# A change to a kernel

A Trainium2 kernel in raw Bass. Each change is traced through the code before it is run; then its result is given, and at the end why.

## The inputs

From the reference program:

~~~python
kernel_name = 'mk_xattn_ffn_d1_seqx_r8_6baa46'
~~~

The reference program's inputs, by name, type and shape:

~~~text
x: float32 [8, 256, 128]
ctx_1024: float32 [8, 256, 128]
L0_xattn_Wq: float32 [128, 128]
L0_xattn_bq: float32 [128]
L0_xattn_Wk: float32 [128, 128]
L0_xattn_bk: float32 [128]
L0_xattn_Wv: float32 [128, 128]
L0_xattn_bv: float32 [128]
L0_xattn_Wo: float32 [128, 128]
L0_xattn_bo: float32 [128]
L0_ffn_Wr: float32 [128, 8]
L0_ffn_br: float32 [8]
L0_ffn_W1: float32 [8, 128, 256]
L0_ffn_b1: float32 [8, 256]
L0_ffn_W2: float32 [8, 256, 128]
L0_ffn_b2: float32 [8, 128]
~~~

## The kernel

This version passes the check below. Parts that the changes do not touch are left out, as marked.

~~~python
import concourse.bass as bass
from concourse import mybir
from contextlib import ExitStack
F32 = mybir.dt.float32
F32R = mybir.dt.float32r
U32 = mybir.dt.uint32
ALU = mybir.AluOpType
ACT = mybir.ActivationFunctionType
AX = mybir.AxisListType
B, S, D = 8, 256, 128
H, DK = 16, 8
E, DF = 8, 256
P = 128
NT = S // P
TILES = E * DF // P
HG = 8
SHIFT_ROW = 4 * DK
EPS = 1e-5
EXP_SCALE = float(DK) ** -0.5
P_BUFS = 8
G_BUFS = 8
W2_LAG = 4
SLOTS = 16
LAG_A, LAG_M, LAG_B, LAG_C, LAG_D = 0, 1, 2, 3, 4
STEPS = B + LAG_D
MISC = {"heads": 1, "ctxT": 2, "wo": 3, "inT": 5, "x2T": 6, "router": 7, "qk": 8, "cwT": 10,
        "shift0": 11, "v": 12}
LN1_STATS, LN1_OUT, LN2_OUT, QK_LO = 2, 4, 5, 9
VALUES = {5: (0, 0), 7: (0, 1), 8: (1, 0), 9: (1, 1), 12: (2, 0), 13: (2, 1)}
MISC_LAG = {"shift1": LAG_M, "heads": LAG_C, "ctxT": LAG_C, "wo": LAG_C, "inT": LAG_A, "qk": LAG_A,
            "x2T": LAG_C, "router": LAG_C, "v": LAG_M, "shift0": LAG_M, "cwT": LAG_C}
BIAS2_SLOT = 8
SETUP_STEP = 1
LOADS_QK, LOADS_V, LOADS_W2, LOADS_TAIL = 4, 2, 3, 4
PARTS_DMAS = 8
ROUTE_CHAIN = 8
class Batch:
    def __init__(self, t, c):
        self.t, self.c = t, c
        self.n = 2 * t + c
        self.par = c % 2
    def back(self, lag):
        return Batch(self.t, self.c - lag)
    def live(self):
        return not isinstance(self.n, int) or 0 <= self.n < B
def stack_dmas(n):
    return PARTS_DMAS * n + (max(n - 2, 0) if isinstance(n, int) else n - 2)
def m_turn(n):
    return 3 if isinstance(n, int) and n + LAG_M < LAG_D else 1
def head_of(n):
    g, j, c = n // HG, n // 4 % 2, n % 4
    return g * HG + c * 2 + j
def wait_alone(eng, semaphore, value):
    if not isinstance(value, int):
        value = eng.to_reg(value)
        eng.wait_ge(semaphore, 1)
    eng.wait_ge(semaphore, value)
def steps(eng, one_step):
    first, last = LAG_D, B
    for c in range(first):
        one_step(Batch(0, c))
    with eng.Fori(first // 2, last // 2) as t:
        one_step(Batch(t, 0))
        one_step(Batch(t, 1))
    for c in range(last, STEPS):
        one_step(Batch(0, c))
def xattn_moe(nc, x, ctx_in, Wq, bq, Wk, bk, Wv, bv, Wo, bo, Wr, br, W1, b1, W2, b2, out):
    es = ExitStack()
    with es:
        def sb(name, shape, dt=F32):
            return es.enter_context(nc.sbuf_tensor(name, shape, dt))
        def ps(name, shape):
            return es.enter_context(nc.psum_tensor(name, shape, F32))
        def sem(name):
            return es.enter_context(nc.semaphore(name))
        x_all = sb("x_all", [P, B * NT, D])
        c_cur = sb("c_cur", [P, 2, NT, D])
        xn = sb("xn", [P, 2, NT, D])
        inT = sb("inT", [P, 2, 2, S])
        q_hi = sb("q_hi", [P, 2, S], F32R)
        q_lo = sb("q_lo", [P, 2, S], F32R)
        k_hi = sb("k_hi", [P, 2, S], F32R)
        k_lo = sb("k_lo", [P, 2, S], F32R)
        Qs = [sb(f"Qs{n}", [P, H, S], F32R) for n in range(2)]
        Ks = [sb(f"Ks{n}", [P, H, S], F32R) for n in range(2)]
        v_pad = sb("v_pad", [P, 2, NT, H, 32])
        negm = sb("negm", [P, 2, NT, H])
# ... lines 88 to 96 left out
        mv = sb("mv", [P, 2, NT, 2])
        rstd = sb("rstd", [P, 2, NT])
        var_eps = sb("var_eps", [P, 2, NT])
        x2n = sb("x2n", [P, NT, D])
# ... lines 101 to 117 left out
        g_t = sb("g_t", [P, G_BUFS, S])
# ... lines 119 to 128 left out
        wv = sb("wv", [P, D])
        wo = sb("wo", [P, D])
        wr = sb("wr", [P, E])
        bq_c = sb("bq_c", [P, 1])
        bk_c = sb("bk_c", [P, 1])
        bv_b = sb("bv_b", [P, 1, D])
        bo_b = sb("bo_b", [P, 1, D])
        br_b = sb("br_b", [P, 1, E])
        w1_hi = sb("w1_hi", [P, TILES, P], F32R)
        w1_lo = sb("w1_lo", [P, TILES, P], F32R)
        w2_hi = sb("w2_hi", [P, TILES, P], F32R)
        w2_lo = sb("w2_lo", [P, TILES, P], F32R)
        w1_in, w2_in = (cw_b[:, n, :, :].rearrange("p e s -> p (e s)").rearrange("p (n d) -> p n d", d=P)
                        for n in range(2))
        b1_in = sb("b1_in", [P, TILES])
        b1_neg = sb("b1_neg", [P, TILES])
        b1_cols = sb("b1_cols", [P, TILES, E])
        b2_in = sb("b2_in", [E, D])
        bias2 = sb("bias2", [E, D])
        s_bank = [ps(f"s_bank{n}", [P, NT, S]) for n in range(2)]
        m_bank = ps("m_bank", [P, NT, S])
        o_bank = ps("o_bank", [P, 2, S])
        z_bank = [ps(f"z_bank{n}", [P, 512]) for n in range(2)]
        y_bank = ps("y_bank", [P, 512])
        misc = ps("misc", [P, 512])
        cw_dram = nc.dram_tensor("cw_scratch", (2, E, S), F32, kind="Internal").ap()
# ... lines 155 to 158 left out
        wv_loaded = sem("wv_loaded")
        wtail_loaded = sem("wtail_loaded")
        w1_loaded = sem("w1_loaded")
        w2_loaded = sem("w2_loaded")
        const_ready = sem("const_ready")
        ident_step = sem("ident_step")
        w_hi_ready = sem("w_hi_ready")
        w_lo_ready = sem("w_lo_ready")
        q_rows_ready = sem("q_rows_ready")
        k_zero = sem("k_zero")
        k_rows_ready = sem("k_rows_ready")
# ... lines 170 to 172 left out
        b1_cols_ready = sem("b1_cols_ready")
        bias2_ready = sem("bias2_ready")
        setup_bias2 = sem("setup_bias2")
# ... lines 176 to 178 left out
        rstd_ready = [sem("ln1_rstd_ready"), sem("ln2_rstd_ready")]
        xn_ready = sem("xn_ready")
        xbo_ready = sem("xbo_ready")
        inT_ps = sem("inT_ps")
        inT_ready = sem("inT_ready")
        qk_ps = sem("qk_ps")
        qk_hi_ready = sem("qk_hi_ready")
        qk_lo_ready = sem("qk_lo_ready")
        v_ps = sem("v_ps")
        v_ready = sem("v_ready")
        stacked = [sem("stacked0"), sem("stacked1")]
        m_ready = sem("m_ready")
        negm_ready = sem("negm_ready")
# ... lines 192 to 207 left out
        x2n_ready = sem("x2n_ready")
# ... lines 209 to 222 left out
        g_ready = sem("g_ready")
# ... lines 224 to 231 left out
        def m_scores(b, h):
            if m_turn(b.n) == 1:
                return m_bank[:, :, :]
            n = (H * b.n + h) % m_turn(b.n)
            return m_bank[:, :, :] if n == 0 else z_bank[n - 1][:, :].rearrange("p (t s) -> p t s", t=NT)
        @block.sync
        def _(sp):
            sp.dma_start(x_all[:, 0:NT, :], x[:, 0:NT, :]).then_inc(x0_loaded, 16)
            sp.dma_start(c_cur[:, 0, :, :], ctx_in[:, 0:NT, :]).then_inc(c_loaded, 16)
            sp.dma_start(wq[:, :], Wq).then_inc(wqk_loaded, 16)
            sp.dma_start(wk[:, :], Wk).then_inc(wqk_loaded, 16)
            sp.dma_start(bq_c[:, :], bq).then_inc(wqk_loaded, 16)
            sp.dma_start(bk_c[:, :], bk).then_inc(wqk_loaded, 16)
            sp.dma_start(x_all[:, NT:, :], x[:, NT:, :]).then_inc(x_loaded, 16)
            def later_loads():
                sp.dma_start(wv[:, :], Wv).then_inc(wv_loaded, 16)
                sp.dma_start(bv_b[:, 0, :], bv.broadcast_to([P, D])).then_inc(wv_loaded, 16)
                sp.dma_start(bo_b[:, 0, :], bo.broadcast_to([P, D])).then_inc(wtail_loaded, 16)
                sp.dma_start(br_b[:, 0, :], br.broadcast_to([P, E])).then_inc(wtail_loaded, 16)
                sp.dma_start(wo[:, :], Wo).then_inc(wtail_loaded, 16)
                sp.dma_start(wr[:, :], Wr).then_inc(wtail_loaded, 16)
                sp.dma_start(w1_in, W1).then_inc(w1_loaded, 16)
                sp.dma_start(w2_in, W2).then_inc(w2_loaded, 16)
                sp.dma_start(b1_in[:, :], b1).then_inc(w2_loaded, 16)
                sp.dma_start(b2_in[:, :], b2).then_inc(w2_loaded, 16)
            def stack(b, g, bb):
                heads = slice(HG * g, HG * (g + 1))
                rows = slice(64 * g, 64 * g + 64)
                parts, scores = 2 * b.n + 2, H * bb.n + HG * (g + 1)
                if not isinstance(b.n, int):
                    parts, scores = sp.to_reg(parts), sp.to_reg(scores)
                sp.wait_ge(qk_lo_ready, parts)
                if bb.live():
                    sp.wait_ge(s_ready, scores)
                if isinstance(b.n, int) and b.n < 2:
                    sp.wait_ge(q_rows_ready, 2 * b.n + g + 1)
                    sp.wait_ge(k_rows_ready, 2 * b.n + g + 1)
                for r, (q, k) in enumerate(((q_hi, k_hi), (q_hi, k_lo), (q_lo, k_hi), (q_lo, k_lo))):
                    part = slice(DK * r, DK * (r + 1))
                    sp.dma_start(Qs[b.par][part, heads, :].bitcast(F32), q[rows, b.par, :].bitcast(F32))\
                      .then_inc(stacked[g], 16)
                    sp.dma_start(Ks[b.par][part, heads, :].bitcast(F32), k[rows, b.par, :].bitcast(F32))\
                      .then_inc(stacked[g], 16)
                if not isinstance(b.n, int) or b.n >= 2:
                    sp.dma_start(Qs[b.par][SHIFT_ROW:SHIFT_ROW + 2, heads, :].bitcast(F32), zero_rows[:, :])\
                      .then_inc(stacked[g], 16)
            def shift(b, g):
                heads = slice(HG * g, HG * (g + 1))
                sp.wait_ge(shift_ready[g], b.n + 1)
                sp.dma_start(Qs[b.par][SHIFT_ROW:SHIFT_ROW + 2, heads, :].bitcast(F32),
                             shift_rows[:, g, :].bitcast(F32)).then_inc(shifts_in[g], 16)
            def one_step(i):
                a, m, bb, cc, dd = (i.back(lag) for lag in (LAG_A, LAG_M, LAG_B, LAG_C, LAG_D))
                if a.live() and not (isinstance(a.n, int) and a.n == 0):
                    sp.dma_start(c_cur[:, a.par, :, :], ctx_in[:, bass.ds(NT * a.n, NT), :])\
                      .then_inc(c_loaded, 16)
                if a.live():
                    stack(a, 0, bb)
                if isinstance(i.n, int) and i.n == 0:
                    stack(a, 1, bb)
                    later_loads()
                if m.live():
                    shift(m, 0)
                if a.live() and not (isinstance(i.n, int) and i.n == 0):
                    stack(a, 1, bb)
                if m.live():
                    shift(m, 1)
                if dd.live():
                    wait_alone(sp, out_ready, dd.n + 2)
                    sp.dma_start(out[:, bass.ds(NT * dd.n, NT), :],
                                 x_all[:, bass.ds(NT * dd.n, NT), :]).then_inc(stored, 16)
# ... lines 303 to 305 left out
        def _(pool):
# ... lines 307 to 311 left out
            pool.memset(eps[:, :], EPS)
            for e in range(E):
                last = pool.memset(expert_no[:, e:e + 1], float(e))
            last.then_inc(const_ready, 1)
            def query_rows(n):
                for g in range(2):
                    pool.memset(Qs[n][:, HG * g:HG * (g + 1), :].bitcast(F32), 0.0).then_inc(q_rows_ready, 1)
            def inverse_root(b, ln):
                pool.wait_ge(aggr_ready[ln], NT * b.n + NT)
                pool.tensor_tensor(var_eps[:, ln, :], mv[:, ln, :, 1], eps[:, :], ALU.add)\
                    .then_inc(vareps_ready[ln], 1)
                pool.wait_ge(vareps_ready[ln], b.n + 1)
                pool.tensor_tensor(rstd[:, ln, :], var_eps[:, ln, :], half[:, :], ALU.pow)\
                    .then_inc(rstd_ready[ln], 1)
            def one_step(i):
                a, cc, dd = (i.back(lag) for lag in (LAG_A, LAG_C, LAG_D))
                if isinstance(i.n, int) and i.n == 0:
                    inverse_root(a, 0)
                    query_rows(0)
                if isinstance(i.n, int) and i.n == 0:
                    query_rows(1)
                    pool.memset(zero_rows[:, :], 0.0)
                    pool.memset(b1_cols[:, :, :], 0.0).then_inc(const_ready, 1)
                for s in range(SLOTS):
                    if dd.live():
                        pool.wait_ge(g_hi_ready, TILES * dd.n + s + 1)
                        pool.tensor_tensor(g_lo[:, s % G_BUFS, :], g_t[:, s % G_BUFS, :],
                                           g_hi[:, s % G_BUFS, :].bitcast(F32), ALU.subtract)\
                            .then_inc(g_lo_ready, 1)
                    if s == LN1_STATS and a.live() and not (isinstance(a.n, int) and a.n == 0):
                        inverse_root(a, 0)
                    if s == MISC["wo"] and cc.live():
                        inverse_root(cc, 1)
                    if s == LN1_OUT + 1 and a.live():
                        pool.wait_ge(wtail_loaded, 16 * LOADS_TAIL)
                        pool.wait_ge(xn_ready, NT * a.n + NT)
                        xb = x_all[:, bass.ds(NT * a.n, NT), :]
                        pool.tensor_tensor(xb, xb, bo_b[:, :, :].broadcast_to([P, NT, D]), ALU.add)\
                            .then_inc(xbo_ready, 1)
                    if s == MISC["x2T"] and cc.live():
                        pool.wait_ge(x2T_copy, 2 * cc.n + 2)
                        pool.tensor_tensor(x2T_lo[:, cc.par, :], x2T[:, :], x2T_hi[:, cc.par, :].bitcast(F32),
                                           ALU.subtract).then_inc(x2T_ready, 1)
                if isinstance(i.n, int) and i.n == SETUP_STEP:
                    pool.wait_ge(w2_loaded, 16 * LOADS_W2)
                    pool.wait_ge(const_ready, 2)
                    for e in range(E):
                        last = pool.tensor_copy(b1_cols[:, 2 * e:2 * e + 2, e], b1_in[:, 2 * e:2 * e + 2])
                    last.then_inc(b1_cols_ready, 1)
                    for k, (w_lo, w_in, w_hi) in enumerate(((w1_lo, w1_in, w1_hi), (w2_lo, w2_in, w2_hi))):
                        pool.wait_ge(w_hi_ready, k + 1)
                        if k == 1:
                            pool.wait_ge(setup_bias2, 1)
                        pool.tensor_tensor(w_lo[:, :, :], w_in, w_hi[:, :, :].bitcast(F32), ALU.subtract)\
                            .then_inc(w_lo_ready, 1)
            pool.wait_ge(const_ready, 1)
            steps(pool, one_step)
        @block.scalar
        def _(act):
            def take_shift(b, g):
                act.wait_ge(shift_ps[g], b.n + 1)
                act.activation(shift_rows[:, g, :], misc[0:2 * HG, 0:S], ACT.Copy).then_inc(shift_ready[g], 1)
            def one_step(i):
                a, m, bb, cc, dd = (i.back(lag) for lag in (LAG_A, LAG_M, LAG_B, LAG_C, LAG_D))
# ... lines 376 to 380 left out
                for s in range(SLOTS):
# ... lines 382 to 388 left out
                    if dd.live():
                        act.wait_ge(g_ready, TILES * dd.n + s + 1)
                        act.activation(g_hi[:, s % G_BUFS, :], g_t[:, s % G_BUFS, :], ACT.Copy)\
                           .then_inc(g_hi_ready, 1)
                    if s == MISC["ctxT"] and cc.live():
                        act.wait_ge(ctxT_ps, cc.n + 1)
                        act.activation(ctxT[:, :], misc[:, 0:S], ACT.Copy).then_inc(ctxT_ready, 1)
                    if s == MISC["inT"] and a.live():
                        act.wait_ge(inT_ps, a.n + 1)
                        act.activation(inT[:, a.par, :, :], misc[:, :].rearrange("p (w t) -> p w t", w=2),
                                       ACT.Copy).then_inc(inT_ready, 1)
                    if s == MISC["qk"] and a.live():
                        act.wait_ge(qk_ps, a.n + 1)
                        act.activation(q_hi[:, a.par, :], misc[:, 0:S], ACT.Identity, bias=bq_c[:, :])\
                           .then_inc(qk_hi_ready, 1)
                        act.activation(k_hi[:, a.par, :], misc[:, S:2 * S], ACT.Identity, bias=bk_c[:, :])\
                           .then_inc(qk_hi_ready, 1)
                    if s == MISC["x2T"] and cc.live():
                        act.wait_ge(x2T_ps, cc.n + 1)
                        act.activation(x2T[:, :], misc[:, 0:S], ACT.Copy).then_inc(x2T_copy, 1)
                        act.activation(x2T_hi[:, cc.par, :], misc[:, 0:S], ACT.Copy).then_inc(x2T_copy, 1)
                    if s == MISC["router"] + 1 and cc.live():
                        act.wait_ge(shifted_ready, cc.n + 1)
# ... lines 412 to 437 left out
        def _(dve):
            def key_rows(n):
                for g in range(2):
                    heads = slice(HG * g, HG * (g + 1))
                    dve.memset(Ks[n][:, heads, :].bitcast(F32), 0.0).then_inc(k_zero, 1)
                    dve.wait_ge(k_zero, 2 * n + g + 1)
                    dve.memset(Ks[n][SHIFT_ROW:SHIFT_ROW + 2, heads, :].bitcast(F32), 1.0)\
                       .then_inc(k_rows_ready, 1)
            dve.memset(empty_turn[:, :], 0.0).then_inc(out_ready, 1)
            def statistics(b, ln, src):
                for t in range(NT):
                    last = dve.bn_stats(stats[:, ln, t, :], src(t))
                last.then_inc(stat_ready[ln], 1)
                wait_alone(dve, stat_ready[ln], b.n + 1)
                for t in range(NT):
                    dve.bn_aggr(mv[:, ln, t, :], stats[:, ln, t, :]).then_inc(aggr_ready[ln], 1)
            def normalise(b, ln, src, dst, done):
                dve.wait_ge(rstd_ready[ln], b.n + 1)
                for t in range(NT):
                    dve.tensor_scalar(dst(t), src(t), mv[:, ln, t, 0:1], rstd[:, ln, t:t + 1],
                                      ALU.subtract, ALU.mult).then_inc(done, 1)
            def split_maxima(b, g):
                whole = negm[:, b.par, :, HG * g:HG * (g + 1)]
                wait_alone(dve, negm_ready, H * b.n + HG * (g + 1))
                dve.tensor_copy(negm_parts[:, g, :, 0, :], whole).then_inc(parts_hi[g], 1)
                dve.wait_ge(parts_hi[g], b.n + 1)
                dve.tensor_tensor(negm_parts[:, g, :, 1, :], whole, negm_parts[:, g, :, 0, :].bitcast(F32),
                                  ALU.subtract).then_inc(parts_ready[g], 1)
            def x_tile(b):
                return lambda t: x_all[:, bass.ds(NT * b.n + t, 1), :]
            def x_batch(b):
                return x_all[:, bass.ds(NT * b.n, NT), :]
            links = [0]
            def link(b, ins):
                links[0] += 1
                ins.then_inc(route_step, 1)
                dve.wait_ge(route_step, ROUTE_CHAIN * b.n + links[0])
            def rank(b):
                links[0] = 0
                dve.wait_ge(router_ps, b.n + 1)
                dve.tensor_tensor(logits[:, :, :], misc[:, 0:NT * E].rearrange("p (t e) -> p t e", t=NT),
                                  br_b[:, :, :].broadcast_to([P, NT, E]), ALU.add).then_inc(logits_ready, 1)
                wait_alone(dve, logits_ready, b.n + 1)
                dve.max(out=top[:, 0, :], in_=logits[:, 0, :])
                link(b, dve.max(out=top[:, 1, :], in_=logits[:, 1, :]))
                dve.tensor_tensor(shifted[:, :, :], logits[:, :, :], top[:, :, 0:1].broadcast_to([P, NT, E]),
                                  ALU.subtract).then_inc(shifted_ready, 1)
                dve.max_index(top_i[:, 0, :], top[:, 0, :], logits[:, 0, :])
                link(b, dve.max_index(top_i[:, 1, :], top[:, 1, :], logits[:, 1, :]))
                link(b, dve.tensor_copy(top_f[:, :, :], top_i[:, :, :]))
# ... lines 488 to 502 left out
            def one_step(i):
                a, m, bb, cc, dd = (i.back(lag) for lag in (LAG_A, LAG_M, LAG_B, LAG_C, LAG_D))
                static = isinstance(i.n, int)
                for s in range(SLOTS):
                    if dd.live():
                        dve.wait_ge(z_ready, TILES * dd.n + s + 1)
                        if s == 0:
                            dve.wait_ge(cw_b_ready, 16 * dd.n + 16)
                        dve.scalar_tensor_tensor(g_t[:, s % G_BUFS, :], z_bank[s % 2][:, 0:S], b1_neg[:, s:s + 1],
                                                 cw_b[:, dd.par, s // 2, :], op0=ALU.max, op1=ALU.mult)\
                           .then_inc(g_ready, 1)
                    if m.live():
                        dve.wait_ge(m_ready, H * m.n + s + 1)
                        dve.tensor_reduce(negm[:, m.par, :, s], m_scores(m, s), AX.X, ALU.max, negate=True)\
                           .then_inc(negm_ready, 1)
                        if s % HG == HG - 1:
                            split_maxima(m, s // HG)
# ... lines 520 to 525 left out
                    if s == MISC["heads"] and cc.live():
# ... lines 527 to 530 left out
                        dve.tensor_tensor(ctxn[:, :, :, :], heads[:, :, :, 0:DK],
                                          rden[:, :, :].rearrange("p t (h o) -> p t h o", o=1)
                                          .broadcast_to([P, NT, H, DK]), ALU.mult).then_inc(ctxn_ready, 1)
                    if s == LN1_OUT and a.live():
                        normalise(a, 0, x_tile(a), lambda t: xn[:, a.par, t, :], xn_ready)
                        if static and i.n == 0:
                            key_rows(0)
# ... lines 538 to 544 left out
                    if s == LN2_OUT and cc.live():
                        normalise(cc, 1, x_tile(cc), lambda t: x2n[:, t, :], x2n_ready)
                    if s == QK_LO and a.live():
                        dve.wait_ge(qk_hi_ready, 2 * a.n + 2)
                        for n, (w_c, hi, lo) in enumerate(((bq_c, q_hi, q_lo), (bk_c, k_hi, k_lo))):
                            dve.scalar_tensor_tensor(lo[:, a.par, :], misc[:, n * S:(n + 1) * S], w_c[:, :],
                                                     hi[:, a.par, :].bitcast(F32), op0=ALU.add,
                                                     op1=ALU.subtract).then_inc(qk_lo_ready, 1)
# ... lines 553 to 583 left out
                if static and i.n == SETUP_STEP:
                    dve.wait_ge(setup_bias2, 1)
                    dve.tensor_tensor(bias2[:, :], misc[0:E, 0:D], b2_in[:, :], ALU.add).then_inc(bias2_ready, 1)
            steps(dve, one_step)
        @block.tensor
        def _(pe):
            taken = {"shift1": lambda b: (shift_ready[1], b.n + 1), "heads": lambda b: (ctxn_ready, b.n + 1),
                     "ctxT": lambda b: (ctxT_ready, b.n + 1), "wo": lambda b: (x2_ready, b.n + 1),
                     "inT": lambda b: (inT_ready, b.n + 1), "qk": lambda b: (qk_lo_ready, 2 * b.n + 2),
# ... lines 593 to 596 left out
            def bank_taken():
                if last_use[0]:
                    name, b = last_use[0]
                    pe.wait_ge(*(taken[name](b) if name in taken else b))
            def transpose(dst, src):
                return pe.transpose(dst, src, ident[0:src.shape[0], 0:src.shape[0]])
# ... lines 603 to 668 left out
            def hidden(b, n, m):
                if n == 0:
                    pe.wait_ge(x2T_ready, b.n + 1)
                    pe.wait_ge(w_lo_ready, 2)
                    if m.live():
                        pe.wait_ge(negm_ready, H * m.n)
                if n >= 2:
                    pe.wait_ge(g_ready, TILES * b.n + n - 1)
                z = z_bank[n % 2][:, 0:S]
                for k, (w, xT) in enumerate(((w1_hi, x2T_hi), (w1_hi, x2T_lo), (w1_lo, x2T_hi))):
                    last = pe.matmul(z, w[:, n, :], xT[:, b.par, :], start=k == 0, stop=k == 2)
                last.then_inc(z_ready, 1)
            def down(b, n):
                pe.wait_ge(g_lo_ready, TILES * b.n + n + 1)
                if n == 0:
                    pe.wait_ge(out_ready, b.n + 1)
                for k, (w, g) in enumerate(((w2_lo, g_hi), (w2_hi, g_hi), (w2_hi, g_lo))):
                    last = pe.matmul(y_bank[:, 0:S], w[:, n, :], g[:, n % G_BUFS, :],
                                     start=n == 0 and k == 0, stop=n == TILES - 1 and k == 2)
                if n == TILES - 1:
                    last.then_inc(y_ready, 1)
# ... lines 690 to 705 left out
            def one_step(i):
# ... lines 707 to 709 left out
                for s in range(SLOTS):
# ... lines 711 to 720 left out
                    if dd.live():
# ... lines 722 to 724 left out
                        if s == BIAS2_SLOT:
                            pe.wait_ge(cwT_ready, dd.n + 1)
                            pe.wait_ge(bias2_ready, 1)
                            pe.matmul(y_bank[:, 0:S], bias2[:, :], cwT[:, dd.par, :], start=False, stop=False)
                    if m.live():
                        if s % HG == 0:
                            pe.wait_ge(stacked[s // HG], 16 * stack_dmas(m.n + 1))
                        ahead = m_turn(m.n) - 1
                        if not isinstance(m.n, int) or H * m.n + s > ahead:
                            pe.wait_ge(negm_ready, H * m.n + s - ahead)
                        scores = m_scores(m, s)
# ... lines 736 to 739 left out
                    for name, slot in MISC.items():
# ... lines 741 to 762 left out
                if isinstance(i.n, int) and i.n == SETUP_STEP:
                    bank_taken()
                    pe.wait_ge(b1_cols_ready, 1)
                    for n in range(TILES):
                        last = pe.matmul(misc[0:E, 0:D], b1_cols[:, n, :], w2_in[:, n, :], start=n == 0,
                                         stop=n == TILES - 1)
                    last.then_inc(setup_bias2, 1)
                    last_use[0] = ("setup", (bias2_ready, 1))
            pe.wait_ge(ident_step, 2)
            steps(pe, one_step)
_INS = ['x', 'ctx_1024', 'L0_xattn_Wq', 'L0_xattn_bq', 'L0_xattn_Wk', 'L0_xattn_bk', 'L0_xattn_Wv', 'L0_xattn_bv',
# ... lines 774 to 789 left out
def kernel(**inputs):
# ... lines 791 to 796 left out
    for name in _INS:
        a = _np.ascontiguousarray(_laid_out(name, _np.asarray(inputs[name])))
        arrays[f"in_{name}_dram"] = a
        args.append(nc.dram_tensor(f"in_{name}_dram", a.shape, _mybir.dt.from_np(a.dtype), kind="ExternalInput").ap())
    args.append(nc.dram_tensor("out_0_dram", (P, B * NT, D), F32, kind="ExternalOutput").ap())
# ... lines 802 to 806 left out
~~~

## The check

Each version is built for the chip and then run in the instruction-level simulator with its race detector on. The run must end, and the outputs must be finite and agree with the reference within bounds. A version can fail by a data race, a semaphore race, a deadlock, NaN or inf, wrong values, a read of memory that it has not written, or a refusal by the build. The simulator fills memory that was never written with NaN and refuses most reads of bytes that still belong to an earlier tile.

## Change 1, to the kernel above

~~~diff
--- before.py
+++ after.py
@@ -18,7 +18,7 @@
 EPS = 1e-5
 EXP_SCALE = float(DK) ** -0.5
 P_BUFS = 8
-G_BUFS = 8
+G_BUFS = 4
 W2_LAG = 4
 SLOTS = 16
 LAG_A, LAG_M, LAG_B, LAG_C, LAG_D = 0, 1, 2, 3, 4
@@ -45,8 +45,6 @@
         return not isinstance(self.n, int) or 0 <= self.n < B
 def stack_dmas(n):
     return PARTS_DMAS * n + (max(n - 2, 0) if isinstance(n, int) else n - 2)
-def m_turn(n):
-    return 3 if isinstance(n, int) and n + LAG_M < LAG_D else 1
 def head_of(n):
     g, j, c = n // HG, n // 4 % 2, n % 4
     return g * HG + c * 2 + j
@@ -77,6 +75,8 @@
         c_cur = sb("c_cur", [P, 2, NT, D])
         xn = sb("xn", [P, 2, NT, D])
         inT = sb("inT", [P, 2, 2, S])
+        q_whole = sb("q_whole", [P, S])
+        k_whole = sb("k_whole", [P, S])
         q_hi = sb("q_hi", [P, 2, S], F32R)
         q_lo = sb("q_lo", [P, 2, S], F32R)
         k_hi = sb("k_hi", [P, 2, S], F32R)
@@ -97,6 +97,9 @@
         mv = sb("mv", [P, 2, NT, 2])
         rstd = sb("rstd", [P, 2, NT])
         var_eps = sb("var_eps", [P, 2, NT])
+        neg_mean = sb("neg_mean", [P, 2, NT])
+        nmr = sb("nmr", [P, 2, NT])
+        minus_one = sb("minus_one", [P, NT])
         x2n = sb("x2n", [P, NT, D])
         x2T = sb("x2T", [P, S])
         x2T_hi = sb("x2T_hi", [P, 2, S], F32R)
@@ -146,9 +149,8 @@
         b2_in = sb("b2_in", [E, D])
         bias2 = sb("bias2", [E, D])
         s_bank = [ps(f"s_bank{n}", [P, NT, S]) for n in range(2)]
-        m_bank = ps("m_bank", [P, NT, S])
         o_bank = ps("o_bank", [P, 2, S])
-        z_bank = [ps(f"z_bank{n}", [P, 512]) for n in range(2)]
+        turn_banks = [ps(f"turn_bank{n}", [P, 512]) for n in range(3)]
         y_bank = ps("y_bank", [P, 512])
         misc = ps("misc", [P, 512])
         cw_dram = nc.dram_tensor("cw_scratch", (2, E, S), F32, kind="Internal").ap()
@@ -165,7 +167,6 @@
         w_hi_ready = sem("w_hi_ready")
         w_lo_ready = sem("w_lo_ready")
         q_rows_ready = sem("q_rows_ready")
-        k_zero = sem("k_zero")
         k_rows_ready = sem("k_rows_ready")
         v_zero = sem("v_zero")
         v_cols_ready = sem("v_cols_ready")
@@ -177,12 +178,14 @@
         aggr_ready = [sem("ln1_aggr_ready"), sem("ln2_aggr_ready")]
         vareps_ready = [sem("ln1_vareps_ready"), sem("ln2_vareps_ready")]
         rstd_ready = [sem("ln1_rstd_ready"), sem("ln2_rstd_ready")]
+        nmr_ready = [sem("ln1_nmr_ready"), sem("ln2_nmr_ready")]
         xn_ready = sem("xn_ready")
         xbo_ready = sem("xbo_ready")
         inT_ps = sem("inT_ps")
         inT_ready = sem("inT_ready")
         qk_ps = sem("qk_ps")
         qk_hi_ready = sem("qk_hi_ready")
+        qk_whole_ready = sem("qk_whole_ready")
         qk_lo_ready = sem("qk_lo_ready")
         v_ps = sem("v_ps")
         v_ready = sem("v_ready")
@@ -229,11 +232,12 @@
         out_ready = sem("out_ready")
         stored = sem("stored")
         block = es.enter_context(nc.Block())
-        def m_scores(b, h):
-            if m_turn(b.n) == 1:
-                return m_bank[:, :, :]
-            n = (H * b.n + h) % m_turn(b.n)
-            return m_bank[:, :, :] if n == 0 else z_bank[n - 1][:, :].rearrange("p (t s) -> p t s", t=NT)
+        def turn_bank(n):
+            return turn_banks[n % 3]
+        def hidden_bank(n, m):
+            return turn_bank(2 * n if m.live() else n)[:, 0:S]
+        def scores_bank(h, d):
+            return turn_bank(2 * h + 1 if d.live() else h)[:, :].rearrange("p (t s) -> p t s", t=NT)
         @block.sync
         def _(sp):
             sp.dma_start(x_all[:, 0:NT, :], x[:, 0:NT, :]).then_inc(x0_loaded, 16)
@@ -257,21 +261,21 @@
             def stack(b, g, bb):
                 heads = slice(HG * g, HG * (g + 1))
                 rows = slice(64 * g, 64 * g + 64)
-                parts, scores = 2 * b.n + 2, H * bb.n + HG * (g + 1)
+                his, los, scores = 2 * b.n + 2, 2 * b.n + 2, H * bb.n + HG * (g + 1)
                 if not isinstance(b.n, int):
-                    parts, scores = sp.to_reg(parts), sp.to_reg(scores)
-                sp.wait_ge(qk_lo_ready, parts)
+                    his, los, scores = sp.to_reg(his), sp.to_reg(los), sp.to_reg(scores)
                 if bb.live():
                     sp.wait_ge(s_ready, scores)
                 if isinstance(b.n, int) and b.n < 2:
                     sp.wait_ge(q_rows_ready, 2 * b.n + g + 1)
                     sp.wait_ge(k_rows_ready, 2 * b.n + g + 1)
-                for r, (q, k) in enumerate(((q_hi, k_hi), (q_hi, k_lo), (q_lo, k_hi), (q_lo, k_lo))):
-                    part = slice(DK * r, DK * (r + 1))
-                    sp.dma_start(Qs[b.par][part, heads, :].bitcast(F32), q[rows, b.par, :].bitcast(F32))\
-                      .then_inc(stacked[g], 16)
-                    sp.dma_start(Ks[b.par][part, heads, :].bitcast(F32), k[rows, b.par, :].bitcast(F32))\
-                      .then_inc(stacked[g], 16)
+                sp.wait_ge(qk_hi_ready, his)
+                for r, dst, src in ((0, Qs, q_hi), (0, Ks, k_hi), (1, Qs, q_hi), (2, Ks, k_hi),
+                                    (2, Qs, q_lo), (1, Ks, k_lo), (3, Qs, q_lo), (3, Ks, k_lo)):
+                    if r == 2 and src is q_lo:
+                        sp.wait_ge(qk_lo_ready, los)
+                    sp.dma_start(dst[b.par][DK * r:DK * (r + 1), heads, :].bitcast(F32),
+                                 src[rows, b.par, :].bitcast(F32)).then_inc(stacked[g], 16)
                 if not isinstance(b.n, int) or b.n >= 2:
                     sp.dma_start(Qs[b.par][SHIFT_ROW:SHIFT_ROW + 2, heads, :].bitcast(F32), zero_rows[:, :])\
                       .then_inc(stacked[g], 16)
@@ -309,6 +313,7 @@
             pool.affine_select(out=ident[:, :], in_=ident[:, :], compare_op=ALU.not_equal, fill=1.0,
                                base=0, pattern=[[-1, P]], channel_multiplier=1).then_inc(ident_step, 1)
             pool.memset(half[:, :], -0.5)
+            pool.memset(minus_one[:, :], -1.0)
             pool.memset(eps[:, :], EPS)
             for e in range(E):
                 last = pool.memset(expert_no[:, e:e + 1], float(e))
@@ -318,11 +323,28 @@
                     pool.memset(Qs[n][:, HG * g:HG * (g + 1), :].bitcast(F32), 0.0).then_inc(q_rows_ready, 1)
             def inverse_root(b, ln):
                 pool.wait_ge(aggr_ready[ln], NT * b.n + NT)
+                pool.tensor_tensor(neg_mean[:, ln, :], mv[:, ln, :, 0], minus_one[:, :], ALU.mult)
                 pool.tensor_tensor(var_eps[:, ln, :], mv[:, ln, :, 1], eps[:, :], ALU.add)\
                     .then_inc(vareps_ready[ln], 1)
                 pool.wait_ge(vareps_ready[ln], b.n + 1)
                 pool.tensor_tensor(rstd[:, ln, :], var_eps[:, ln, :], half[:, :], ALU.pow)\
                     .then_inc(rstd_ready[ln], 1)
+                pool.wait_ge(rstd_ready[ln], b.n + 1)
+                pool.tensor_tensor(nmr[:, ln, :], neg_mean[:, ln, :], rstd[:, ln, :], ALU.mult)\
+                    .then_inc(nmr_ready[ln], 1)
+            def prepare_experts(k):
+                if k == 0:
+                    pool.wait_ge(w2_loaded, 16 * LOADS_W2)
+                    pool.wait_ge(const_ready, 2)
+                    for e in range(E):
+                        last = pool.tensor_copy(b1_cols[:, 2 * e:2 * e + 2, e], b1_in[:, 2 * e:2 * e + 2])
+                    last.then_inc(b1_cols_ready, 1)
+                else:
+                    pool.wait_ge(setup_bias2, 1)
+                w_lo, w_in, w_hi = ((w1_lo, w1_in, w1_hi), (w2_lo, w2_in, w2_hi))[k]
+                pool.wait_ge(w_hi_ready, k + 1)
+                pool.tensor_tensor(w_lo[:, :, :], w_in, w_hi[:, :, :].bitcast(F32), ALU.subtract)\
+                    .then_inc(w_lo_ready, 1)
             def one_step(i):
                 a, cc, dd = (i.back(lag) for lag in (LAG_A, LAG_C, LAG_D))
                 if isinstance(i.n, int) and i.n == 0:
@@ -348,26 +370,26 @@
                         xb = x_all[:, bass.ds(NT * a.n, NT), :]
                         pool.tensor_tensor(xb, xb, bo_b[:, :, :].broadcast_to([P, NT, D]), ALU.add)\
                             .then_inc(xbo_ready, 1)
+                    if s == QK_LO and isinstance(i.n, int) and i.n in (SETUP_STEP, SETUP_STEP + 1):
+                        prepare_experts(i.n - SETUP_STEP)
+                    if s == QK_LO and a.live():
+                        pool.wait_ge(qk_whole_ready, 2 * a.n + 2)
+                        for whole, hi, lo in ((q_whole, q_hi, q_lo), (k_whole, k_hi, k_lo)):
+                            pool.tensor_tensor(lo[:, a.par, :], whole[:, :], hi[:, a.par, :].bitcast(F32),
+                                               ALU.subtract).then_inc(qk_lo_ready, 1)
                     if s == MISC["x2T"] and cc.live():
                         pool.wait_ge(x2T_copy, 2 * cc.n + 2)
                         pool.tensor_tensor(x2T_lo[:, cc.par, :], x2T[:, :], x2T_hi[:, cc.par, :].bitcast(F32),
                                            ALU.subtract).then_inc(x2T_ready, 1)
-                if isinstance(i.n, int) and i.n == SETUP_STEP:
-                    pool.wait_ge(w2_loaded, 16 * LOADS_W2)
-                    pool.wait_ge(const_ready, 2)
-                    for e in range(E):
-                        last = pool.tensor_copy(b1_cols[:, 2 * e:2 * e + 2, e], b1_in[:, 2 * e:2 * e + 2])
-                    last.then_inc(b1_cols_ready, 1)
-                    for k, (w_lo, w_in, w_hi) in enumerate(((w1_lo, w1_in, w1_hi), (w2_lo, w2_in, w2_hi))):
-                        pool.wait_ge(w_hi_ready, k + 1)
-                        if k == 1:
-                            pool.wait_ge(setup_bias2, 1)
-                        pool.tensor_tensor(w_lo[:, :, :], w_in, w_hi[:, :, :].bitcast(F32), ALU.subtract)\
-                            .then_inc(w_lo_ready, 1)
             pool.wait_ge(const_ready, 1)
             steps(pool, one_step)
         @block.scalar
         def _(act):
+            def normalise(b, ln, dst, done):
+                act.wait_ge(nmr_ready[ln], b.n + 1)
+                for t in range(NT):
+                    act.activation(dst[:, t, :], x_all[:, bass.ds(NT * b.n + t, 1), :], ACT.Identity,
+                                   bias=nmr[:, ln, t:t + 1], scale=rstd[:, ln, t:t + 1]).then_inc(done, 1)
             def take_shift(b, g):
                 act.wait_ge(shift_ps[g], b.n + 1)
                 act.activation(shift_rows[:, g, :], misc[0:2 * HG, 0:S], ACT.Copy).then_inc(shift_ready[g], 1)
@@ -390,6 +412,10 @@
                         act.wait_ge(g_ready, TILES * dd.n + s + 1)
                         act.activation(g_hi[:, s % G_BUFS, :], g_t[:, s % G_BUFS, :], ACT.Copy)\
                            .then_inc(g_hi_ready, 1)
+                    if s == LN1_OUT and a.live():
+                        normalise(a, 0, xn[:, a.par, :, :], xn_ready)
+                    if s == LN2_OUT and cc.live():
+                        normalise(cc, 1, x2n, x2n_ready)
                     if s == MISC["ctxT"] and cc.live():
                         act.wait_ge(ctxT_ps, cc.n + 1)
                         act.activation(ctxT[:, :], misc[:, 0:S], ACT.Copy).then_inc(ctxT_ready, 1)
@@ -403,6 +429,10 @@
                            .then_inc(qk_hi_ready, 1)
                         act.activation(k_hi[:, a.par, :], misc[:, S:2 * S], ACT.Identity, bias=bk_c[:, :])\
                            .then_inc(qk_hi_ready, 1)
+                        act.activation(q_whole[:, :], misc[:, 0:S], ACT.Identity, bias=bq_c[:, :])\
+                           .then_inc(qk_whole_ready, 1)
+                        act.activation(k_whole[:, :], misc[:, S:2 * S], ACT.Identity, bias=bk_c[:, :])\
+                           .then_inc(qk_whole_ready, 1)
                     if s == MISC["x2T"] and cc.live():
                         act.wait_ge(x2T_ps, cc.n + 1)
                         act.activation(x2T[:, :], misc[:, 0:S], ACT.Copy).then_inc(x2T_copy, 1)
@@ -439,10 +469,7 @@
             def key_rows(n):
                 for g in range(2):
                     heads = slice(HG * g, HG * (g + 1))
-                    dve.memset(Ks[n][:, heads, :].bitcast(F32), 0.0).then_inc(k_zero, 1)
-                    dve.wait_ge(k_zero, 2 * n + g + 1)
-                    dve.memset(Ks[n][SHIFT_ROW:SHIFT_ROW + 2, heads, :].bitcast(F32), 1.0)\
-                       .then_inc(k_rows_ready, 1)
+                    dve.memset(Ks[n][:, heads, :].bitcast(F32), 1.0).then_inc(k_rows_ready, 1)
             dve.memset(empty_turn[:, :], 0.0).then_inc(out_ready, 1)
             def statistics(b, ln, src):
                 for t in range(NT):
@@ -451,11 +478,6 @@
                 wait_alone(dve, stat_ready[ln], b.n + 1)
                 for t in range(NT):
                     dve.bn_aggr(mv[:, ln, t, :], stats[:, ln, t, :]).then_inc(aggr_ready[ln], 1)
-            def normalise(b, ln, src, dst, done):
-                dve.wait_ge(rstd_ready[ln], b.n + 1)
-                for t in range(NT):
-                    dve.tensor_scalar(dst(t), src(t), mv[:, ln, t, 0:1], rstd[:, ln, t:t + 1],
-                                      ALU.subtract, ALU.mult).then_inc(done, 1)
             def split_maxima(b, g):
                 whole = negm[:, b.par, :, HG * g:HG * (g + 1)]
                 wait_alone(dve, negm_ready, H * b.n + HG * (g + 1))
@@ -508,12 +530,12 @@
                         dve.wait_ge(z_ready, TILES * dd.n + s + 1)
                         if s == 0:
                             dve.wait_ge(cw_b_ready, 16 * dd.n + 16)
-                        dve.scalar_tensor_tensor(g_t[:, s % G_BUFS, :], z_bank[s % 2][:, 0:S], b1_neg[:, s:s + 1],
+                        dve.scalar_tensor_tensor(g_t[:, s % G_BUFS, :], hidden_bank(s, m), b1_neg[:, s:s + 1],
                                                  cw_b[:, dd.par, s // 2, :], op0=ALU.max, op1=ALU.mult)\
                            .then_inc(g_ready, 1)
                     if m.live():
                         dve.wait_ge(m_ready, H * m.n + s + 1)
-                        dve.tensor_reduce(negm[:, m.par, :, s], m_scores(m, s), AX.X, ALU.max, negate=True)\
+                        dve.tensor_reduce(negm[:, m.par, :, s], scores_bank(s, dd), AX.X, ALU.max, negate=True)\
                            .then_inc(negm_ready, 1)
                         if s % HG == HG - 1:
                             split_maxima(m, s // HG)
@@ -531,10 +553,8 @@
                         dve.tensor_tensor(ctxn[:, :, :, :], heads[:, :, :, 0:DK],
                                           rden[:, :, :].rearrange("p t (h o) -> p t h o", o=1)
                                           .broadcast_to([P, NT, H, DK]), ALU.mult).then_inc(ctxn_ready, 1)
-                    if s == LN1_OUT and a.live():
-                        normalise(a, 0, x_tile(a), lambda t: xn[:, a.par, t, :], xn_ready)
-                        if static and i.n == 0:
-                            key_rows(0)
+                    if s == LN1_OUT and static and i.n == 0:
+                        key_rows(0)
                     if s == MISC["wo"] and cc.live():
                         dve.wait_ge(wo_ps, cc.n + 1)
                         dve.wait_ge(xbo_ready, cc.n + 1)
@@ -542,14 +562,6 @@
                                           x_batch(cc), ALU.add).then_inc(x2_ready, 1)
                         wait_alone(dve, x2_ready, cc.n + 1)
                         statistics(cc, 1, x_tile(cc))
-                    if s == LN2_OUT and cc.live():
-                        normalise(cc, 1, x_tile(cc), lambda t: x2n[:, t, :], x2n_ready)
-                    if s == QK_LO and a.live():
-                        dve.wait_ge(qk_hi_ready, 2 * a.n + 2)
-                        for n, (w_c, hi, lo) in enumerate(((bq_c, q_hi, q_lo), (bk_c, k_hi, k_lo))):
-                            dve.scalar_tensor_tensor(lo[:, a.par, :], misc[:, n * S:(n + 1) * S], w_c[:, :],
-                                                     hi[:, a.par, :].bitcast(F32), op0=ALU.add,
-                                                     op1=ALU.subtract).then_inc(qk_lo_ready, 1)
                     if s == MISC["router"] and cc.live():
                         rank(cc)
                     if s == MISC["router"] + 1 and cc.live():
@@ -583,13 +595,13 @@
                     dve.tensor_scalar(b1_neg[:, :], b1_in[:, :], -1.0, None, ALU.mult).then_inc(b1_neg_ready, 1)
                 if static and i.n == SETUP_STEP:
                     dve.wait_ge(setup_bias2, 1)
-                    dve.tensor_tensor(bias2[:, :], misc[0:E, 0:D], b2_in[:, :], ALU.add).then_inc(bias2_ready, 1)
+                    dve.tensor_tensor(bias2[:, :], y_bank[0:E, 0:D], b2_in[:, :], ALU.add).then_inc(bias2_ready, 1)
             steps(dve, one_step)
         @block.tensor
         def _(pe):
             taken = {"shift1": lambda b: (shift_ready[1], b.n + 1), "heads": lambda b: (ctxn_ready, b.n + 1),
                      "ctxT": lambda b: (ctxT_ready, b.n + 1), "wo": lambda b: (x2_ready, b.n + 1),
-                     "inT": lambda b: (inT_ready, b.n + 1), "qk": lambda b: (qk_lo_ready, 2 * b.n + 2),
+                     "inT": lambda b: (inT_ready, b.n + 1), "qk": lambda b: (qk_whole_ready, 2 * b.n + 2),
                      "x2T": lambda b: (x2T_copy, 2 * b.n + 2), "router": lambda b: (logits_ready, b.n + 1),
                      "v": lambda b: (v_ready, b.n + 1), "shift0": lambda b: (shift_ready[0], b.n + 1),
                      "cwT": lambda b: (cwT_ready, b.n + 1)}
@@ -672,9 +684,11 @@
                     pe.wait_ge(w_lo_ready, 2)
                     if m.live():
                         pe.wait_ge(negm_ready, H * m.n)
-                if n >= 2:
-                    pe.wait_ge(g_ready, TILES * b.n + n - 1)
-                z = z_bank[n % 2][:, 0:S]
+                elif m.live() and n >= 2:
+                    pe.wait_ge(negm_ready, H * m.n + n - 1)
+                elif n >= 3:
+                    pe.wait_ge(g_ready, TILES * b.n + n - 2)
+                z = hidden_bank(n, m)
                 for k, (w, xT) in enumerate(((w1_hi, x2T_hi), (w1_hi, x2T_lo), (w1_lo, x2T_hi))):
                     last = pe.matmul(z, w[:, n, :], xT[:, b.par, :], start=k == 0, stop=k == 2)
                 last.then_inc(z_ready, 1)
@@ -682,6 +696,7 @@
                 pe.wait_ge(g_lo_ready, TILES * b.n + n + 1)
                 if n == 0:
                     pe.wait_ge(out_ready, b.n + 1)
+                    pe.wait_ge(bias2_ready, 1)
                 for k, (w, g) in enumerate(((w2_lo, g_hi), (w2_hi, g_hi), (w2_hi, g_lo))):
                     last = pe.matmul(y_bank[:, 0:S], w[:, n, :], g[:, n % G_BUFS, :],
                                      start=n == 0 and k == 0, stop=n == TILES - 1 and k == 2)
@@ -724,19 +739,28 @@
                         hidden(dd, s, m)
                         if s == BIAS2_SLOT:
                             pe.wait_ge(cwT_ready, dd.n + 1)
-                            pe.wait_ge(bias2_ready, 1)
                             pe.matmul(y_bank[:, 0:S], bias2[:, :], cwT[:, dd.par, :], start=False, stop=False)
                     if m.live():
                         if s % HG == 0:
                             pe.wait_ge(stacked[s // HG], 16 * stack_dmas(m.n + 1))
-                        ahead = m_turn(m.n) - 1
-                        if not isinstance(m.n, int) or H * m.n + s > ahead:
-                            pe.wait_ge(negm_ready, H * m.n + s - ahead)
-                        scores = m_scores(m, s)
+                        if dd.live():
+                            if s >= 1:
+                                pe.wait_ge(g_ready, TILES * dd.n + s)
+                        elif H * m.n + s >= 3:
+                            pe.wait_ge(negm_ready, H * m.n + max(s - 2, 0))
+                        scores = scores_bank(s, dd)
                         for t in range(NT):
                             last = pe.matmul(scores[:, t, :], Qs[m.par][:, s, t * P:(t + 1) * P],
                                              Ks[m.par][:, s, :], start=True, stop=True)
                         last.then_inc(m_ready, 1)
+                    if isinstance(i.n, int) and i.n == SETUP_STEP and s >= SLOTS // 2:
+                        if s == SLOTS // 2:
+                            pe.wait_ge(b1_cols_ready, 1)
+                        for n in (2 * s - TILES, 2 * s - TILES + 1):
+                            last = pe.matmul(y_bank[0:E, 0:D], b1_cols[:, n, :], w2_in[:, n, :], start=n == 0,
+                                             stop=n == TILES - 1)
+                        if n == TILES - 1:
+                            last.then_inc(setup_bias2, 1)
                     for name, slot in MISC.items():
                         b = i.back(MISC_LAG[name])
                         if slot == s and b.live():
@@ -760,14 +784,6 @@
                     for t in range(NT):
                         last = transpose(y_bank[:, t * P:(t + 1) * P], yT[:, t * P:(t + 1) * P])
                     last.then_inc(out_ps, 1)
-                if isinstance(i.n, int) and i.n == SETUP_STEP:
-                    bank_taken()
-                    pe.wait_ge(b1_cols_ready, 1)
-                    for n in range(TILES):
-                        last = pe.matmul(misc[0:E, 0:D], b1_cols[:, n, :], w2_in[:, n, :], start=n == 0,
-                                         stop=n == TILES - 1)
-                    last.then_inc(setup_bias2, 1)
-                    last_use[0] = ("setup", (bias2_ready, 1))
             pe.wait_ge(ident_step, 2)
             steps(pe, one_step)
 _INS = ['x', 'ctx_1024', 'L0_xattn_Wq', 'L0_xattn_bq', 'L0_xattn_Wk', 'L0_xattn_bk', 'L0_xattn_Wv', 'L0_xattn_bv',
~~~

### Trace

1. The diff in order.
- `G_BUFS` 8 to 4: ring depth of `g_t`, `g_hi`, `g_lo`.
- `m_turn` goes; `q_whole`, `k_whole`, `neg_mean`, `nmr`, `minus_one` are added.
- `m_bank` and `z_bank` become three `turn_banks`, with `hidden_bank` and `scores_bank`.
- `k_zero` goes; `nmr_ready`, `qk_whole_ready` come.
- `stack` waits `qk_hi_ready` first and `qk_lo_ready` before the third pair.
- Pool: `minus_one`, a longer `inverse_root`, `prepare_experts` at slot 9 of steps 1 and 2, and the lo parts.
- Scalar: both `normalise` calls and the whole copies.
- Vector: `key_rows` is one memset; `normalise` and the lo parts go; bias2 reads `y_bank`.
- Tensor: new waits in `hidden` and scores, `bias2_ready` in `down`, the setup matmuls into `y_bank` at slots 8 to 15 of step 1.

2. Space. PSUM holds 2 `s_bank`, `o_bank`, 3 turn banks, `y_bank`, `misc`: 8 banks, as before. Three rings lose 4 KiB each per partition; the additions take about 2 KiB. It closes.

3. Ring of 4. Does the g_t write at tile s meet readers of tile s-4? Vector waits `z_ready` for s. The three lines before the bias2 slot end with `hidden(dd, s, m)`, as the diff context shows; the `down` call is in the unseen rest. With `W2_LAG = 4`, `down` of s-4 ahead of `hidden(s)` waits `g_lo_ready` for s-4, so scalar and Pool have read that slot. The Trainium skill states that matmuls complete in program order, so `z_ready` also covers the matmul reads of `g_hi` and `g_lo`. Depth 4 is then exactly enough, conditional on that order.

4. Turn banks, scores only (steps 1 to 3). Head s uses bank s%3. At m.n=0, s=3 the wait is `negm_ready` >= 1, so head 0 is read. At m.n=1, s=0 it is >= 16: all of batch 0. At s=15 it is 16n+13: head 12 is read, the occupant of bank 0. Correct.

5. Both live (steps 4 to 8). Tile n is turn 2n, head h is turn 2h+1. Tile 2 takes bank 1, last used by head 0; its wait is 16·m.n+1. Head 1 takes bank 0, last used by tile 0; its wait is `g_ready` 16·dd.n+1. Tile 15 takes bank 0 from head 13, waiting 16·m.n+14. Head 15 takes bank 1 from tile 14, waiting 16·dd.n+15. At n=0 `negm_ready` >= 16·m.n clears all older scores; tile 15 of the prior batch was covered by its `down`, which follows g_lo. Vector picks banks by the same `m` and `dd`, and loop steps 4 to 7 have both live, matching `live()`.

6. Step 9: dd=5, m not live. Tile 1 takes bank 1, which head 15 of batch 7 used (turn 31). `hidden` has no negm wait here for n=0, 1 or 2. Does anything else order vector's read? `split_maxima(m, 1)` waits `negm_ready` 16n+16 before releasing `parts_ready[1]`, and the shift1 use of misc has lag `LAG_M`, so it belongs to the same step as those maxima. Its call is left out, but it consumes the second half's parts, which exist only after slot 15, so it sits in step 8's tail ahead of step 9's hidden tiles. Tensor must wait for those parts, hence for head 15's reduction. Closed through that edge, not by a printed line.

7. Dd only: tile n in bank n%3 waits `g_ready` 16n'+n-2, so tile n-3 is read. Tile 3 waits +1. Correct.

8. Query and key parts. Who frees `q_whole`, a single buffer? Scalar rewrites it after `qk_ps` of a+1. Tensor issues that at slot 8 of step a+1, after waiting `stacked[0]` at slot 0, whose lo DMAs waited `qk_lo_ready` 2a+2 from Pool. Closed. Tensor reuses misc after `qk_whole_ready` 2n+2; vector no longer reads it there. Scalar is strict FIFO by the Trainium skill, so the hi copies precede.

9. `stack`: rows are Q hi,hi,lo,lo and K hi,lo,hi,lo at r=0..3, the same product. There are still 8 DMAs, so `stack_dmas` agrees. Ks rows 34 to 127 are now 1.0, while Qs there stays 0 from `query_rows`; products are zero. Rows 32 and 33 stay 1.

10. Layer norm. `x*rstd + (-mean*rstd)` is right. `neg_mean` comes before the `var_eps` instruction whose semaphore Pool waits, and Pool's core k touches only its own 16 partitions. Does vector's next `mv` write meet Pool's read? At step a+1 vector has passed `m_ready` of batch a, which needs stacked, qk, xn and nmr. For LN2, `router_ps` of cc needs x2n. Pool's next `rstd` write follows its own waits on `xn_ready` or `x2T_copy`, both after scalar's normalise. Closed. The x_all update with `bo_b` still waits `xn_ready`.

11. Deadlock in setup. At step 1 slot 8 tensor waits `b1_cols_ready`. Pool reaches slot 9 needing nmr and `xn_ready` of batch 1 and the loads, none from a later tensor slot. Pool then waits `w_hi_ready` 1, whose producer is unseen. Even a producer at the end of step 1 is reachable, since tensor frees misc through `qk_whole_ready`, not the lo parts. At step 2 Pool waits `setup_bias2`, given at step 1 slot 15. No cycle appears.

12. `y_bank`: its setup sum sits alone in the bank, 2 tiles per slot, n=0 to 15. Vector reads after `setup_bias2`; `down` at n=0 waits `bias2_ready`. Ordered.

13. Scalar's slot 5 wait on LN2 nmr depends on vector slot 3 and tensor slot 3, both behind nothing from scalar slot 5. No circle.

14. Nothing traced fails. The riskiest access is tile 1 of step 9 in bank 1, held by the shift1 parts dependence of step 6, next to the depth-4 ring. The forecast is a pass.

Verdict before the run: it passes the check (chance of passing: 80 in 100).

### Result

The version deadlocked.

~~~text
DeadlockException: Deadlock detected!
simulate(): machine quiescent with 53 timeline(s) still parked — deadlock:
  core 0 I-1686: parked on SemWait { wait: SyncWait { sync_type: semaphore, id: 142, ant_name: Some("m_ready"), wait_mode: sem_ge_imm, wait_value: Some(1), wait_reg: None }, receive_overhead_ns: 7 }
  core 0 I-2714: parked on SemWait { wait: SyncWait { sync_type: semaphore, id: 140, ant_name: Some("stacked0"), wait_mode: sem_ge_imm, wait_value: Some(128), wait_reg: None }, receive_overhead_ns: 29 }
[cut]
~~~

## Trying a fix

Two of 53 parked timelines are printed; the rest is cut. `m_ready` >= 1 is vector's wait for head 0 of batch 0. `stacked0` >= 128 is tensor's wait before it, 16 * 8 copies. The sync queue issues only five of those eight in `stack(a, 0, bb)`, then waits `qk_lo_ready` >= 2. The change moved the lo parts to Pool, slot `QK_LO` = 9. At slot `LN1_OUT + 1` = 5 of step 0 Pool first waits `wtail_loaded` >= 64, and those four loads stand in `later_loads()`, called after both stacks. So the sync queue waits for Pool and Pool for the sync queue. Vector's old lo parts had no printed wait on the tail loads. A repair must issue the tail loads before the first wait on the lo parts. Calling `later_loads()` first does so, keeps Pool's order, and covers `stack(a, 1, bb)` too.

~~~diff
--- before.py
+++ after.py
@@ -290,9 +290,10 @@
                     sp.dma_start(c_cur[:, a.par, :, :], ctx_in[:, bass.ds(NT * a.n, NT), :])\
                       .then_inc(c_loaded, 16)
+                if isinstance(i.n, int) and i.n == 0:
+                    later_loads()
                 if a.live():
                     stack(a, 0, bb)
                 if isinstance(i.n, int) and i.n == 0:
                     stack(a, 1, bb)
-                    later_loads()
                 if m.live():
                     shift(m, 0)
~~~

The loads carry no wait and write buffers not used before them, so Pool passes slot 5, gives the lo parts and frees both stacks. Counts and space stay the same. In step 1 Pool needs `w_hi_ready` >= 1 before its lo parts, and its producer is left out, but no printed wait closes a circle. Hidden risks are the shared turn banks at step 9 and the ring of 4, whose `down` order is likely but unseen. A pass is likelier than not. Chance of passing: 82 in 100.

The patched version passed the check.

The run confirms that issuing the loads first cures the fault; the patched version was not run on a chip. The cause says "issues only five of those eight"; four precede the wait. "A repair must issue the tail loads" first is too strong: Pool's lo parts could move ahead of its `wtail_loaded` wait. That wait stays, so the stacks still depend on the tail loads.

## Why change 1 failed

The rule comes from the code: an engine stuck at a wait never issues the instructions behind it. A semaphore whose increments come only from those instructions cannot release the engine, directly or through another one.

Before the change, vector gave the lo parts, and its printed lines up to `QK_LO` in step 0 wait on no tail load, so sync could reach `later_loads()`. The cycle lies in program order on two queues, so a chip would hang too.

The trace in hindsight. Step 11 went wrong. It passed Pool's way to slot 9 as "needing nmr and `xn_ready` of batch 1 and the loads, none from a later tensor slot", which assumed the loads were already issued and looked only at tensor. Its "No cycle appears" is false, and step 14's forecast of a pass rests on it. No step ran sync and Pool through step 0. Step 8 closed on "the lo DMAs waited `qk_lo_ready` 2a+2 from Pool", and step 9 counted the copies, but neither asked what Pool must pass first.

Listing Pool's waits before slot 9 at `i.n == 0` against sync's issue order would have shown the fault, and would have shown that the patched version has none there.

The turn counts of steps 4, 5 and 7 hold against the printed lines. Steps 3 and 6 rest in part on left-out lines. None of them bears on this result.

To carry over. When a semaphore's producer moves to another engine, list every wait that engine passes before the increment in each step, the first included, and check that none depends, directly or through another engine, on something the consumer issues only after its own wait, including DMAs that load weights.
